# A change to a kernel

A Trainium2 kernel in raw Bass for eight cores. Each change is traced through the code before it is run; then its result is given, and at the end why.

## The inputs

From the reference program:

~~~python
kernel_name = 'mk_seq_postln_d1_jaxref_2048_e5bb43'
def setup_inputs(seed: int = 0):
    np.random.seed(seed)
    _w = jnp.asarray
    def _L0_attn_setup():
        import jax, jax.numpy as jnp
        import numpy as np
        H, KVH, DH = (16, 4, 128)
        EPS = 1e-08
        def _rmsnorm(t, gamma):
            ms = jnp.mean(t * t, axis=-1, keepdims=True)
            return t * jax.lax.rsqrt(ms + EPS) * gamma
        key = jax.random.key(seed)
        ks = jax.random.split(key, 5)
        d = H * DH
        kv_d = KVH * DH
        x = jax.random.normal(ks[0], (2, 2048, d), dtype=jnp.float32)
        Wq = jax.random.normal(ks[1], (d, d), dtype=jnp.float32) * d ** (-0.5)
        Wk = jax.random.normal(ks[2], (d, kv_d), dtype=jnp.float32) * d ** (-0.5)
        Wv = jax.random.normal(ks[3], (d, kv_d), dtype=jnp.float32) * d ** (-0.5)
        Wo = jax.random.normal(ks[4], (d, d), dtype=jnp.float32) * d ** (-0.5)
        q_gamma = jnp.ones((DH,), dtype=jnp.float32)
        k_gamma = jnp.ones((DH,), dtype=jnp.float32)
        return {'x': x, 'Wq': Wq, 'Wk': Wk, 'Wv': Wv, 'Wo': Wo, 'q_gamma': q_gamma, 'k_gamma': k_gamma}
    _L0_attn_in = _L0_attn_setup()
    def _L0_ffn_setup():
        import jax, jax.numpy as jnp
        import numpy as np
        DIM_IN = 2048
        DIM_HIDDEN = 8192
        key = jax.random.key(seed)
        k_x, k_g, k_u, k_d = jax.random.split(key, 4)
        s_in = 1.0 / np.sqrt(DIM_IN)
        s_hid = 1.0 / np.sqrt(DIM_HIDDEN)
        x = jax.random.normal(k_x, (4, 2048, DIM_IN), dtype=jnp.float32)
        w_gate = jax.random.uniform(k_g, (DIM_HIDDEN, DIM_IN), jnp.float32, -s_in, s_in)
        w_up = jax.random.uniform(k_u, (DIM_HIDDEN, DIM_IN), jnp.float32, -s_in, s_in)
        w_down = jax.random.uniform(k_d, (DIM_IN, DIM_HIDDEN), jnp.float32, -s_hid, s_hid)
        return {'x': x, 'w_gate': w_gate, 'w_up': w_up, 'w_down': w_down}
    _L0_ffn_in = _L0_ffn_setup()
    _d = {
        "L0_attn_x": _L0_attn_in["x"],
        "L0_attn_Wq": _L0_attn_in["Wq"],
        "L0_attn_Wk": _L0_attn_in["Wk"],
        "L0_attn_Wv": _L0_attn_in["Wv"],
        "L0_attn_Wo": _L0_attn_in["Wo"],
        "L0_attn_q_gamma": _L0_attn_in["q_gamma"],
        "L0_attn_k_gamma": _L0_attn_in["k_gamma"],
        "L0_ffn_w_gate": _L0_ffn_in["w_gate"],
        "L0_ffn_w_up": _L0_ffn_in["w_up"],
        "L0_ffn_w_down": _L0_ffn_in["w_down"],
    }
    _x0 = _d["L0_attn_x"]
    _d["L0_attn_x"] = jax.random.normal(jax.random.fold_in(jax.random.key(seed), 1), (2, 4096, 2048), dtype=_x0.dtype)
    del _x0
    return _d
~~~

## The kernel

This version passes the check below.

~~~python
import numpy as np
from contextlib import ExitStack
import concourse.bass as bass
import concourse.mybir as mybir
from concourse.bass_utils import run_bass_kernel_spmd
F32 = mybir.dt.float32
F16 = mybir.dt.float16
BF16 = mybir.dt.bfloat16
AX = mybir.AxisListType.X
OP = mybir.AluOpType
ACT = mybir.ActivationFunctionType
B, S, D = 2, 4096, 2048
H, KVH, DH = 16, 4, 128
HID = 8192
NT = 8
NKT = S // 128
NH = NT * H
EPS_RMS = 1e-8
EPS_LN = 1e-5
BIG = 3.0e38
PRING = 12288
TRING = 16384
def item(i):
    hg, s = i // 32, i // 4 % 8
    return hg, s, 7 - s, 4 * hg + i % 4
CH = []
NCH = []
for _i in range(NH):
    _nb = item(_i)[2] + 1
    _kb, _c = 0, 0
    while _kb < _nb:
        _w = 1 if (_nb - _kb) % 2 else 2
        CH.append((_i, _c, _kb, _w))
        _kb += _w
        _c += 1
    NCH.append(_c)
NC = len(CH)
LASTC = [max(n for n in range(NC) if CH[n][0] == i) for i in range(NH)]
MORE = [sum(NCH[j] > 2 for j in range(i + 1)) for i in range(NH)]
PTC = [sum(NCH[j] for j in range(i % 4, i + 1, 4)) for i in range(NH)]
MANY = [sum(NCH[j] > 1 for j in range(i + 1)) for i in range(NH)]
QN = 384
QD = []
_blk = 0
for _n in range(NC):
    _blk += CH[_n][3]
    _prev = QD[-1] if QD else 0
    QD.append(min(QN, int(QN * _blk / (576 * 0.95)), _prev // 16 * 16 + 16))
TM = []
for _n in range(NC):
    _q = QD[_n] - (QD[_n - 1] if _n else 0)
    _w = CH[_n][3]
    TM.append((TM[-1] if TM else 0.0) + (_w * 0.432 + 0.884 * _q if QD[_n] < QN else _w * 0.9))
def upto(times):
    return [sum(t <= TM[n] for t in times) for n in range(NC)]
def span(table, n):
    return range(table[n - 1] if n else 0, table[n])
def when_q(m):
    return TM[min(n for n in range(NC) if QD[n] >= m)]
TEND = [TM[LASTC[i]] for i in range(NH)]
NORM = upto([t + 4.0 for t in TEND])
PV0 = [0]
PVT = []
for _p in range(NH // 2):
    _k = 4 * (item(2 * _p)[2] + 1)
    _len = TEND[2 * _p + 1] - (TEND[2 * _p - 1] if _p else 0.0)
    for _j in range(_k):
        _t = TEND[2 * _p + 1] + (18.0 if _p < 52 else 13.0) + 0.6 * _len * _j / _k
        PVT.append(max(_t, PVT[-1] + (1.5 if _j == 0 else 0.0) if PVT else 0.0))
    PV0.append(PV0[-1] + _k)
VD = upto(PVT)
ZEV = [sum(PV0[p + 1] <= v for p in range(NH // 2)) for v in VD]
QEV = upto([when_q(16 * (u + 1)) for u in range(24)])
XLD = upto([when_q(16 * (u + 1)) + 0.3 for u in range(24)])
_qn = []
for _u in range(24):
    for _j in range(6):
        _qn.append(max(when_q(16 * (_u + 1)) + 5.0 + 1.2 * _j, _qn[-1] if _qn else 0.0))
QNORM = upto(_qn)
QSQ = upto([when_q(16 * (u + 1)) + 2.5 for u in range(24)])
QTR = upto([_qn[6 * u + 5] + 1.0 for u in range(24)])
WPLACE = [0, 1, 2, 3, 4, 0, 1, 2, 3, 5, 6, 4, 0, 1, 2, 3]
WNTH = [WPLACE[:k + 1].count(WPLACE[k]) for k in range(16)]
WFREE = {11: 29, 12: 30, 13: 31, 14: 32, 15: 61}
WQL = upto([60.0, TEND[31] + 20.0, TEND[31] + 50.0, when_q(4 * WFREE[11]) + 0.3,
            TEND[63] + 20.0, TEND[63] + 45.0, TEND[63] + 70.0, when_q(4 * WFREE[15]) + 0.3])
_t3 = TEND[95]
WOL = upto([_t3 + 16.0 + 12.0 * k for k in range(8)])
WOC = upto([_t3 + 16.0 + 12.0 * (k // 4) + 9.0 + 0.8 * (k % 4) for k in range(32)])
FLD = upto([when_q(QN) + 0.3 + 8.0 * k for k in range(5)])
def ring(sizes, cap):
    offs, olds, cur = [], [], 0
    for k, w in enumerate(sizes):
        if cur + w > cap:
            cur = 0
        old = [j for j in range(max(0, k - 40), k)
               if offs[j] < cur + w and cur < offs[j] + sizes[j]]
        live = []
        for j in old:
            if not any(offs[m] < offs[j] + sizes[j] and offs[j] < offs[m] + sizes[m]
                       and offs[m] <= max(offs[j], cur) and
                       offs[m] + sizes[m] >= min(offs[j] + sizes[j], cur + w)
                       for m in range(j + 1, k)):
                live.append(j)
        offs.append(cur)
        olds.append(live)
        cur += w
    return offs, olds
NF = 3
POFF, POLD = ring([512 * (item(i)[2] + 1) for i in range(NH)], PRING)
TOFF, TOLD = ring([1024 * (item(2 * p)[2] + 1) for p in range(NH // 2)], TRING)
def build_program():
    nc = bass.Bass("TRN2", target_bir_lowering=False,
                   dynamic_dma_scratch_size=2048)
    def inp(name, shape):
        return nc.dram_tensor(name, shape, F32, kind="ExternalInput").ap()
    xkv_d = inp("xkv", [8, 4, 128, 4, 512])
    xa_d = inp("xa", [8, 128, 2, 1024])
    xt_d = inp("xt", [NT, 128, 16, 128])
    xq_d = inp("xq", [NT, 128, D])
    wq_d = inp("wq", [16, 128, 4, 512])
    wkv_d = inp("wkv", [8, 128, 2, 1024])
    wo_d = inp("wo", [2, 8, 128, 2, 1024])
    wg_d = inp("wg", [64, 128, 16, 128])
    wu_d = inp("wu", [64, 128, 16, 128])
    wd_d = inp("wd", [64, 128, 4, 512])
    gq_d = inp("gq", [128, DH])
    gk_d = inp("gk", [128, DH])
    mask_d = inp("mask", [128, 512])
    eye_d = nc.inline_tensor(np.eye(128, dtype=np.float32), "eye").ap()
    out_d = nc.dram_tensor("out", [NT * 128, D], F32, kind="ExternalOutput").ap()
    TE, VE, SE, SY, GP = nc.tensor, nc.vector, nc.scalar, nc.sync, nc.gpsimd
    AT_C = 2176
    AT_QZ = AT_C + 3072
    AT_KV = AT_QZ + 32768
    AT_WQ = AT_KV + 65536
    AT_P = AT_WQ + 40960
    AT_XT = AT_P + 24576
    AT_PT = AT_XT + 16384
    AT_EX = AT_PT + 32768
    def at(name, shape, dtype, offset):
        return nc.alloc_sbuf_tensor_at(name, shape, dtype, offset=offset)
    gq = at("gq_s", [128, DH], F32, AT_C)
    gk = at("gk_s", [128, DH], F32, AT_C + 512)
    half = at("half", [128, 4], F32, AT_C + 1024)
    one = at("one", [128, 4], F32, AT_C + 1056)
    mx = at("mx", [128, 8, 4], F32, AT_C + 1088)
    el = at("el", [128, 8, 4], F32, AT_C + 1216)
    ww = at("ww", [128, 8, 4], F32, AT_C + 1344)
    jw = at("jw", [128, 8, 4], F32, AT_C + 1472)
    mm = at("mm", [128, 8], F32, AT_C + 1600)
    ll = at("ll", [128, 8], F32, AT_C + 1632)
    rl = at("rl", [128, 8], F32, AT_C + 1664)
    qs = at("qs", [128, 2, 4], F32, AT_C + 1696)
    qe = at("qe", [128, 2, 4], F32, AT_C + 1728)
    qr = at("qr", [128, 2, 4], F32, AT_C + 1760)
    ks = at("ks", [128, 2, 4], F32, AT_C + 2304)
    ke = at("ke", [128, 2, 4], F32, AT_C + 2336)
    kr = at("kr", [128, 2, 4], F32, AT_C + 2368)
    sa = at("sa", [128, 8, 2], F32, AT_C + 2400)
    sm = at("sm", [128, 8], F32, AT_C + 2464)
    nm = at("nm", [128, 8], F32, AT_C + 2496)
    sv = at("sv", [128, 8], F32, AT_C + 2528)
    se = at("se", [128, 8], F32, AT_C + 2560)
    rs = at("rs", [128, 8], F32, AT_C + 2592)
    sb = at("sb", [128, 8, 4], F32, AT_C + 2624)
    sc = at("sc", [128, 8, 2], F32, AT_C + 2752)
    qz = at("qz", [128, H, 1024], F16, AT_QZ)
    kv = at("kv", [128, KVH, 8192], F16, AT_KV)
    wqr = [at(f"wqr{i}", [128, 4, 512], F32, AT_WQ + 8192 * i if i < 5 else
              AT_KV + 8192 * (i - 5)) for i in range(7)]
    mask32 = at("mask32", [128, 512], F32, AT_EX)
    mask = at("mask_s", [128, 512], BF16, AT_EX + 2048)
    idm32 = at("idm32", [128, 128], F32, AT_EX + 3072)
    idm = at("idm", [128, 128], BF16, AT_EX + 3584)
    q16 = [at(f"q16_{i}", [128, 512], F16, AT_EX + 8192 + 1024 * i) for i in range(2)]
    def sem(name):
        return nc.alloc_semaphore(name)
    d_gam = sem("d_gam")
    d_mask = sem("d_mask")
    s_mask = sem("s_mask")
    s_one = sem("s_one")
    s_half = sem("s_half")
    s_gneg = sem("s_gneg")
    d_wq = [sem(f"d_wq{i}") for i in range(7)]
    d_qt = [sem(f"d_qt{i}") for i in range(2)]
    d_kt = [sem(f"d_kt{i}") for i in range(2)]
    d_xt = [sem(f"d_xt{i}") for i in range(2)]
    s_vev = sem("s_vev")
    s_qn = sem("s_qn")
    s_qsq = sem("s_qsq")
    s_qeps = sem("s_qeps")
    s_qr = sem("s_qr")
    s_qsc = sem("s_qsc")
    def square_q(u, src):
        p = u % 2
        if u >= 2:
            SE.wait_ge(d_qt[p], 16 * (u // 2))
            SE.wait_ge(s_qeps, u - 1)
        for j in range(4):
            sq = SE.activation(q16[p][:, 128 * j:128 * (j + 1)],
                               src[:, 128 * j:128 * (j + 1)], ACT.Square,
                               accum_out=qs[:, p, j:j + 1])
        sq.then_inc(s_qsq, 1)
    def normalise_q(j, u, src):
        p = u % 2
        if j == 0:
            GP.wait_ge(s_qsq, u + 1)
            GP.tensor_scalar(qe[:, p, :], qs[:, p, :], 1.0, DH * EPS_RMS,
                             OP.mult, OP.add).then_inc(s_qeps, 1)
            GP.wait_ge(s_qeps, u + 1)
            GP.tensor_tensor(qr[:, p, :], qe[:, p, :], half[:], op=OP.pow).then_inc(s_qr, 1)
        elif j < 5:
            if j == 1:
                GP.wait_ge(s_qr, u + 1)
            h = j - 1
            GP.tensor_scalar(src[:, 128 * h:128 * (h + 1)], src[:, 128 * h:128 * (h + 1)],
                             qr[:, p, h:h + 1], None, OP.mult).then_inc(s_qsc, 1)
        else:
            GP.wait_ge(s_qsc, 4 * u + 4)
            GP.tensor_tensor(q16[p][:].rearrange("p (a b) -> p a b", a=4),
                             src[:].rearrange("p (a b) -> p a b", a=4),
                             gq[:].unsqueeze(1).broadcast_to([128, 4, DH]),
                             op=OP.mult).then_inc(s_qn, 1)
    def transpose_q(u, hg, s):
        SY.wait_ge(s_qn, u + 1)
        SY.dma_start_transpose(qz[:, 4 * hg:4 * hg + 4, 128 * s:128 * (s + 1)],
                               q16[u % 2][:]).then_inc(d_qt[u % 2], 16)
    xs = [at(f"xs{i}", [128, 2, 1024], F32, (AT_XT if i < 2 else AT_P) + 8192 * (i % 2))
          for i in range(4)]
    x16 = [at(f"x16_{i}", [128, 16, 512], F16, AT_XT if i == 0 else AT_P) for i in range(2)]
    wkv = at("wkv_s", [128, 16, 1024], F16, AT_PT)
    stg = [at(f"stg{i}", [128, 2048], F32, AT_QZ + 8192 + 8192 * i) for i in range(3)]
    q32a = [at(f"q32a{i}", [128, 512], F32,
               (AT_WQ + 3 * 8192 if i < 4 else AT_P + 16384) + 2048 * (i % 4)) for i in range(8)]
    sqk = at("sqk", [128, 512], F32, AT_EX + 4096)
    k16 = [at(f"k16_{i}", [128, 512], F16, AT_EX + 6144 + 1024 * i) for i in range(2)]
    psa = nc.psum_tensor("psa", [128, 8, 512], F32)
    pa = psa.__enter__()
    d_a0 = [sem(f"d_a0_{i}") for i in range(2)]
    d_xa = [sem(f"d_xa{i}") for i in range(4)]
    d_stg = [sem(f"d_stg{i}") for i in range(3)]
    s_wkvc = sem("s_wkvc")
    s_xc = sem("s_xc")
    s_qa = sem("s_qa")
    s_qaev = sem("s_qaev")
    s_qaes = sem("s_qaes")
    s_kvmm = sem("s_kvmm")
    s_ksq = sem("s_ksq")
    s_kred = sem("s_kred")
    s_keps = sem("s_keps")
    s_kr = sem("s_kr")
    s_kn = sem("s_kn")
    def load_stage(m):
        if m >= 3:
            k = m - 3
            if k < 8:
                SE.wait_ge(s_wkvc, k + 1)
            else:
                SE.wait_ge(s_xc, k - 7)
        if m < 8:
            SE.dma_start(stg[m % 3][:], wkv_d[m].rearrange("p a b -> p (a b)")
                         ).then_inc(d_stg[m % 3], 16)
        else:
            SE.dma_start(stg[m % 3][:],
                         xkv_d[(m - 8) // 4, (m - 8) % 4].rearrange("p a b -> p (a b)")
                         ).then_inc(d_stg[m % 3], 16)
    def cast_x(k):
        kb, c = k // 4, k % 4
        VE.wait_ge(d_stg[(k + 8) % 3], 16 * ((k + 8) // 3 + 1))
        if kb < 2 and c == 0:
            VE.wait_ge(s_qa, 6 if kb == 0 else 8)
        if kb >= 2 and c == 0:
            VE.wait_ge(s_kvmm, 4 * (kb - 1))
        VE.tensor_copy(x16[kb % 2][:, 4 * c:4 * c + 4, :],
                       stg[(k + 8) % 3][:]).then_inc(s_xc, 1)
    def front_sync():
        for dc in range(2):
            SY.dma_start(wqr[0][:, dc, :], wq_d[0, :, dc, :]).then_inc(d_a0[dc], 16)
            SY.dma_start(xs[0][:, dc, :], xa_d[0, :, dc, :]).then_inc(d_a0[dc], 16)
        SY.dma_start(wqr[0][:, 2:4, :], wq_d[0, :, 2:4, :]).then_inc(d_wq[0], 16)
        SY.dma_start(xs[1][:], xa_d[1]).then_inc(d_xa[1], 16)
        SY.dma_start(gq[:], gq_d).then_inc(d_gam, 16)
        SY.dma_start(gk[:], gk_d).then_inc(d_gam, 16)
        for b in range(2, 8):
            if b % 2 == 0:
                SY.dma_start(wqr[b // 2][:], wq_d[b // 2]).then_inc(d_wq[b // 2], 16)
            if b >= 4:
                SY.wait_ge(s_qa, b - 3)
            SY.dma_start(xs[b % 4][:], xa_d[b]).then_inc(d_xa[b % 4], 16)
        SY.dma_start(mask32[:], mask_d).then_inc(d_mask, 16)
        SY.dma_start(idm32[:], eye_d).then_inc(d_mask, 16)
        for kt in range(NKT):
            SY.wait_ge(s_kn, kt + 1)
            SY.dma_start_transpose(kv[:, :, 128 * kt:128 * (kt + 1)],
                                   k16[kt % 2][:]).then_inc(d_kt[kt % 2], 16)
            if kt < 8:
                transpose_q(kt, 0, kt)
    def front_scalar():
        SE.wait_ge(d_a0[1], 32)
        for m in range(3):
            load_stage(m)
        for m in range(8):
            SE.wait_ge(d_stg[m % 3], 16 * (m // 3 + 1))
            SE.copy(wkv[:, 2 * m:2 * m + 2, :], stg[m % 3][:]).then_inc(s_wkvc, 1)
            load_stage(m + 3)
        for m in range(11, 15):
            load_stage(m)
        SE.wait_ge(s_qa, 8)
        for j in range(4, 8):
            SE.copy(q32a[j][:], pa[:, j, :]).then_inc(s_qaes, 1)
        for kt in range(NKT):
            SE.wait_ge(s_kvmm, kt + 1)
            if kt >= 1:
                SE.wait_ge(s_kred, kt)
            SE.activation(sqk[:], pa[:, 2 * (kt % 4), :], ACT.Square).then_inc(s_ksq, 1)
            SE.copy(kv[:, :, 4096 + 128 * kt:4096 + 128 * (kt + 1)],
                    pa[:, 2 * (kt % 4) + 1, :]).then_inc(s_vev, 1)
            if kt < 8:
                if kt < 4:
                    SE.wait_ge(s_qaev, kt + 1)
                else:
                    SE.wait_ge(s_qaes, kt - 3)
                square_q(kt, q32a[kt])
            if 15 + kt < 40:
                load_stage(15 + kt)
            if kt in (9, 13, 17, 21):
                b = 4 + (kt - 9) // 4
                SE.dma_start(wqr[WPLACE[b]][:], wq_d[b]).then_inc(d_wq[WPLACE[b]], 16)
            if kt in (28, 29):
                SE.dma_start(xt[kt - 28][:], xt_d[kt - 28]).then_inc(d_xt[kt - 28], 16)
    def front_vector():
        VE.memset(half[:], -0.5).then_inc(s_half, 1)
        VE.memset(one[:], -1.0).then_inc(s_one, 1)
        VE.wait_ge(d_gam, 32)
        VE.tensor_scalar(gq[:], gq[:], -1.0, None, op0=OP.mult).then_inc(s_gneg, 1)
        for k in range(4):
            cast_x(k)
        VE.wait_ge(d_mask, 32)
        VE.tensor_copy(mask[:], mask32[:])
        VE.tensor_copy(idm[:], idm32[:]).then_inc(s_mask, 1)
        VE.wait_ge(s_qa, 8)
        for j in range(4):
            VE.tensor_copy(q32a[j][:], pa[:, j, :]).then_inc(s_qaev, 1)
        for kt in range(NKT):
            if 4 + kt < 32:
                cast_x(4 + kt)
            p = kt % 2
            VE.wait_ge(s_ksq, kt + 1)
            VE.tensor_reduce(ks[:, p, :], sqk[:].rearrange("p (a b) -> p a b", a=4),
                             axis=AX, op=OP.add).then_inc(s_kred, 1)
            VE.wait_ge(s_kr, kt + 1)
            if kt >= 2:
                VE.wait_ge(d_kt[p], 16 * (kt // 2))
            for h in range(4):
                ap = VE.scalar_tensor_tensor(k16[p][:, 128 * h:128 * (h + 1)],
                                             pa[:, 2 * (kt % 4), 128 * h:128 * (h + 1)],
                                             kr[:, p, h:h + 1], gk[:],
                                             op0=OP.mult, op1=OP.mult)
            ap.then_inc(s_kn, 1)
    def front_gpsimd():
        GP.wait_ge(s_half, 1)
        GP.wait_ge(s_one, 1)
        GP.wait_ge(s_gneg, 1)
        for kt in range(NKT):
            p = kt % 2
            GP.wait_ge(s_kred, kt + 1)
            GP.tensor_scalar(ke[:, p, :], ks[:, p, :], 1.0 / DH, EPS_RMS,
                             OP.mult, OP.add).then_inc(s_keps, 1)
            GP.wait_ge(s_keps, kt + 1)
            GP.tensor_tensor(kr[:, p, :], ke[:, p, :], half[:], op=OP.pow).then_inc(s_kr, 1)
            if kt < 8:
                for j in range(6):
                    normalise_q(j, kt, q32a[kt])
    def front_tensor():
        for dc in range(16):
            b = dc // 2
            if dc < 2:
                TE.wait_ge(d_a0[dc], 32)
            if dc == 2:
                TE.wait_ge(d_wq[0], 16)
            if dc >= 4 and dc % 4 == 0:
                TE.wait_ge(d_wq[dc // 4], 16)
            if dc >= 2 and dc % 2 == 0:
                TE.wait_ge(d_xa[b % 4], 16 * (b // 4 + (0 if b == 4 else 1)))
            for s in range(NT):
                mq = TE.matmul(pa[:, s, :], xs[b % 4][:, dc % 2, 128 * s:128 * (s + 1)],
                               wqr[dc // 4][:, dc % 4, :], start=(dc == 0), stop=(dc == 15))
            if dc % 2 == 1:
                mq.then_inc(s_qa, 1)
        for kt in range(NKT):
            kb, j, o = kt // 4, kt % 4, 2 * (kt % 4)
            if j == 0:
                TE.wait_ge(s_xc, 4 * (kb + 1))
            if kt == 0:
                TE.wait_ge(s_wkvc, 8)
                TE.wait_ge(s_qaev, 2)
            if kt == 1:
                TE.wait_ge(s_qaev, 4)
            if kt == 2:
                TE.wait_ge(s_qaes, 2)
            if kt == 3:
                TE.wait_ge(s_qaes, 4)
            if kt >= 4:
                TE.wait_ge(s_kn, kt - 3)
                TE.wait_ge(s_vev, kt - 3)
            for dc in range(16):
                TE.matmul(pa[:, o, :], x16[kb % 2][:, dc, 128 * j:128 * (j + 1)],
                          wkv[:, dc, 0:512], start=(dc == 0), stop=(dc == 15))
                mk = TE.matmul(pa[:, o + 1, :], x16[kb % 2][:, dc, 128 * j:128 * (j + 1)],
                               wkv[:, dc, 512:1024], start=(dc == 0), stop=(dc == 15))
            mk.then_inc(s_kvmm, 1)
    xt = [at(f"xt{i}", [128, 16, 128], F32, AT_XT + 8192 * i) for i in range(2)]
    front_sync()
    front_scalar()
    front_vector()
    front_gpsimd()
    front_tensor()
    psa.__exit__(None, None, None)
    pr = at("pr", [128, PRING], F16, AT_P)
    pt = at("pt", [128, TRING], F16, AT_PT)
    q32 = [at(f"q32_{i}", [128, 512], F32, AT_EX + 4096 + 2048 * i) for i in range(2)]
    f = at("f", [128, NT, D], F32, AT_WQ)
    woa = at("woa", [128, 16, 1024], F16, AT_KV)
    wob = at("wob", [128, 16, 1024], F16, AT_KV + 32768)
    wst = [at(f"wst{i}", [128, 2048], F32, AT_KV + 32768 + 8192 * i) for i in range(2)]
    ctx_c = ExitStack()
    pss = [ctx_c.enter_context(nc.psum_tensor(f"pss{i}", [128, 1024], F32)) for i in range(3)]
    psv = ctx_c.enter_context(nc.psum_tensor("psv", [128, 512], F32))
    psq = ctx_c.enter_context(nc.psum_tensor("psq", [128, 512], F32))
    d_pt = [sem(f"d_pt{i}") for i in range(4)]
    d_wst = [sem(f"d_wst{i}") for i in range(2)]
    d_f = [sem(f"d_f{i}") for i in range(8)]
    s_sc = sem("s_sc")
    s_min = sem("s_min")
    s_mm = sem("s_mm")
    s_exp = sem("s_exp")
    s_ww = sem("s_ww")
    s_ll = sem("s_ll")
    s_jw = sem("s_jw")
    s_jv = sem("s_jv")
    s_rl = sem("s_rl")
    s_nrm = sem("s_nrm")
    s_pv = sem("s_pv")
    s_zev = sem("s_zev")
    s_qb = sem("s_qb")
    s_qe = sem("s_qe")
    s_woa = sem("s_woa")
    s_o = sem("s_o")
    s_or = sem("s_or")
    def q_matmul(m):
        u, dc = m // 16, m % 16
        idx = 4 * (1 + u // 8) + dc // 4
        if dc == 0:
            TE.wait_ge(d_xt[u % 2], 16 * (u // 2 + 1))
            if u == 0:
                TE.wait_ge(s_kn, NKT)
                TE.wait_ge(s_vev, NKT)
            if u > 0:
                TE.wait_ge(s_qe, u)
        if dc % 4 == 0 and u % 8 == 0:
            TE.wait_ge(d_wq[WPLACE[idx]], 16 * WNTH[idx])
        mq = TE.matmul(psq[:], xt[u % 2][:, dc, :], wqr[WPLACE[idx]][:, dc % 4, :],
                       start=(dc == 0), stop=(dc == 15))
        if dc % 4 == 3:
            mq.then_inc(s_qb, 1)
    def v_matmul(v):
        p = max(q for q in range(NH // 2) if PV0[q] <= v)
        kt = v - PV0[p]
        hg, s, g, _ = item(2 * p)
        if kt == 0:
            TE.wait_ge(d_pt[2 * p % 4], 16 * PTC[2 * p])
            TE.wait_ge(d_pt[(2 * p + 1) % 4], 16 * PTC[2 * p + 1])
            if p > 0:
                TE.wait_ge(s_zev, p)
            else:
                TE.wait_ge(s_vev, NKT)
        mv = TE.matmul(psv[:, 0:256], kv[:, hg, 4096 + 128 * kt:4096 + 128 * (kt + 1)],
                       pt[:, TOFF[p] + 256 * kt:TOFF[p] + 256 * (kt + 1)],
                       start=(kt == 0), stop=(kt == 4 * g + 3))
        if kt == 4 * g + 3:
            mv.then_inc(s_pv, 1)
    def first_half(banks, m):
        s, h, j = m // 32, m % 32 // 2, m % 2
        if m % 32 == 0:
            TE.wait_ge(s_zev, 2 * (24 + s) + 2)
            if s == 0:
                TE.wait_ge(s_exp, NC)
            if s == 3:
                TE.wait_ge(s_zev, 64)
            if s >= 4:
                TE.wait_ge(s_or, s - 3)
        mo = TE.matmul(banks[s % 4][:, 512 * j:512 * (j + 1)], qz[:, h, 128 * s:128 * (s + 1)],
                       woa[:, h, 512 * j:512 * (j + 1)], start=(h == 0), stop=(h == H - 1))
        if m % 32 == 31:
            mo.then_inc(s_o, 1)
    def add_rows(banks, a, s):
        sl = f[:, s, 1024 * a:1024 * (a + 1)]
        VE.wait_ge(s_o, 8 * a + s + 1)
        if a == 0:
            VE.wait_ge(d_f[s], 16)
        VE.scalar_tensor_tensor(sl, sl, 2.0, banks[s % 4][:], op0=OP.mult, op1=OP.add,
                                accum_out=sa[:, s, a:a + 1]).then_inc(s_or, 1)
    def joint_tensor():
        TE.wait_ge(s_mask, 1)
        for n in range(NC):
            i, c, kb, nb = CH[n]
            hg, s, g, h = item(i)
            if n < 3:
                TE.wait_ge(s_kn, NKT - 3 + n)
                TE.wait_ge(s_vev, NKT - 3 + n)
            if n == 3:
                TE.wait_ge(s_kn, NKT)
                TE.wait_ge(s_vev, NKT)
            if n >= 3:
                TE.wait_ge(s_exp, n - 2)
            if i == 0:
                TE.wait_ge(d_kt[0], 32 * (kb + nb))
                TE.wait_ge(d_kt[1], 32 * (kb + nb))
            if c == 0 and i % 4 == 0:
                TE.wait_ge(d_qt[i // 4 % 2], 16 * (i // 8 + 1))
            for j in range(nb):
                diagonal = kb + j == g
                ms = TE.matmul(pss[n % 3][:, 512 * j:512 * (j + 1)],
                               qz[:, h, 128 * s:128 * (s + 1)],
                               kv[:, hg, 512 * (kb + j):512 * (kb + j + 1)],
                               start=True, stop=not diagonal)
                if diagonal:
                    ms = TE.matmul(pss[n % 3][:, 512 * j:512 * (j + 1)], idm[:], mask[:],
                                   start=False, stop=True)
            ms.then_inc(s_sc, 1)
            for v in span(VD, n):
                v_matmul(v)
            for m in span(QD, n):
                q_matmul(m)
        left = sum(PV0[p] >= VD[-1] for p in range(NH // 2))
        done = 0
        TE.wait_ge(s_woa, 32)
        for v in range(VD[-1], PV0[-1]):
            if v in PV0:
                ahead = 32 * NF * (PV0.index(v) - (NH // 2 - left) + 1) // left
                for m in range(done, ahead):
                    first_half(pss, m)
                done = ahead
            v_matmul(v)
    def normalise_p(i):
        g = item(i)[2]
        VE.wait_ge(s_rl, i + 1)
        o = POFF[i]
        for n in range(LASTC[i] - NCH[i] + 1, LASTC[i] + 1):
            _, c, kb, nb = CH[n]
            sl = pr[:, o + 512 * kb:o + 512 * (kb + nb)]
            if NCH[i] > 1:
                VE.tensor_scalar(sl, sl, ww[:, i % 8, c:c + 1], rl[:, i % 8:i % 8 + 1],
                                 op0=OP.mult, op1=OP.mult).then_inc(s_nrm, 1)
            else:
                VE.tensor_scalar(sl, sl, rl[:, i % 8:i % 8 + 1], None,
                                 op0=OP.mult).then_inc(s_nrm, 1)
    def values_out(p):
        hg, s, g, h = item(2 * p)
        SE.wait_ge(s_pv, p + 1)
        SE.copy(qz[:, h:h + 2, 128 * s:128 * (s + 1)], psv[:, 0:256]).then_inc(s_zev, 1)
    def joint_vector():
        for n in range(NC):
            i, c, kb, nb = CH[n]
            k = i % 8
            last = c == NCH[i] - 1
            VE.wait_ge(s_sc, n + 1)
            VE.tensor_reduce(mx[:, k, c:c + 1], pss[n % 3][:, 0:512 * nb],
                             axis=AX, op=OP.min).then_inc(s_min, 1)
            if last:
                if c > 0:
                    VE.wait_ge(s_min, n + 1)
                    VE.tensor_reduce(mm[:, k:k + 1], mx[:, k, 0:c + 1],
                                     axis=AX, op=OP.min).then_inc(s_mm, 1)
            for j in span(NORM, n):
                normalise_p(j)
        for j in range(NORM[-1], NH):
            normalise_p(j)
        for s in range(NF):
            add_rows(pss, 0, s)
    def joint_scalar():
        for n in range(NC):
            i, c, kb, nb = CH[n]
            k = i % 8
            for p in span(ZEV, n):
                values_out(p)
            for u in span(QEV, n):
                SE.wait_ge(s_qb, 4 * (u + 1))
                if u >= 2:
                    SE.wait_ge(s_qn, 8 + u - 1)
                SE.copy(q32[u % 2][:], psq[:]).then_inc(s_qe, 1)
            if c == 0:
                for j in POLD[i]:
                    SE.wait_ge(d_pt[j % 4], 16 * PTC[j])
            SE.wait_ge(s_min, n + 1)
            SE.activation(pr[:, POFF[i] + 512 * kb:POFF[i] + 512 * (kb + nb)],
                          pss[n % 3][:, 0:512 * nb], ACT.Exp, bias=mx[:, k, c:c + 1],
                          scale=-1.0, accum_out=el[:, k, c:c + 1]).then_inc(s_exp, 1)
            if c > 0 and c == NCH[i] - 1:
                SE.wait_ge(s_mm, MANY[i])
                SE.activation(ww[:, k, 0:c + 1], mx[:, k, 0:c + 1], ACT.Exp,
                              bias=mm[:, k:k + 1], scale=-1.0).then_inc(s_ww, 1)
            for u in span(QSQ, n):
                SE.wait_ge(s_qe, u + 1)
                square_q(8 + u, q32[u % 2])
            for u in span(XLD, n):
                if u + 2 < 24:
                    SE.dma_start(xt[u % 2][:], xt_d[(u + 2) % 8]).then_inc(d_xt[u % 2], 16)
            for w in span(WQL, n):
                idx = 8 + w
                if idx == 10:
                    SE.wait_ge(s_pv, 16)
                if idx > 10:
                    SE.wait_ge(s_qb, WFREE[idx])
                SE.dma_start(wqr[WPLACE[idx]][:], wq_d[idx]).then_inc(d_wq[WPLACE[idx]], 16)
            for w in span(WOL, n):
                if w >= 2:
                    SE.wait_ge(s_woa, 4 * (w - 1))
                if w == 1:
                    SE.wait_ge(s_pv, 48)
                SE.dma_start(wst[w % 2][:], wo_d[0, w].rearrange("p a b -> p (a b)")
                             ).then_inc(d_wst[w % 2], 16)
            for s in span(FLD, n):
                if s == 0:
                    SE.wait_ge(s_qb, 96)
                SE.dma_start(f[:, s, :], xq_d[s]).then_inc(d_f[s], 16)
        for s in range(FLD[-1], 5):
            SE.dma_start(f[:, s, :], xq_d[s]).then_inc(d_f[s], 16)
        for p in range(ZEV[-1], NH // 2):
            values_out(p)
    def joint_gpsimd():
        for n in range(NC):
            i, c, kb, nb = CH[n]
            k = i % 8
            if c == NCH[i] - 1:
                if c > 0:
                    GP.wait_ge(s_ww, MANY[i])
                    GP.tensor_tensor(jw[:, k, 0:c + 1], ww[:, k, 0:c + 1], el[:, k, 0:c + 1],
                                     op=OP.mult).then_inc(s_jw, 1)
                    GP.wait_ge(s_jw, MANY[i])
                    if c == 3:
                        GP.tensor_tensor(jw[:, k, 0:2], jw[:, k, 0:2], jw[:, k, 2:4],
                                         op=OP.add).then_inc(s_jv, 1)
                    if c == 2:
                        GP.tensor_tensor(jw[:, k, 0:1], jw[:, k, 0:1], jw[:, k, 2:3],
                                         op=OP.add).then_inc(s_jv, 1)
                    if c >= 2:
                        GP.wait_ge(s_jv, MORE[i])
                    GP.tensor_tensor(ll[:, k:k + 1], jw[:, k, 0:1], jw[:, k, 1:2],
                                     op=OP.add).then_inc(s_ll, 1)
                    GP.wait_ge(s_ll, MANY[i])
                    GP.tensor_tensor(rl[:, k:k + 1], ll[:, k:k + 1], one[:, 0:1],
                                     op=OP.pow).then_inc(s_rl, 1)
                else:
                    GP.wait_ge(s_exp, n + 1)
                    GP.tensor_tensor(rl[:, k:k + 1], el[:, k, 0:1], one[:, 0:1],
                                     op=OP.pow).then_inc(s_rl, 1)
            for m in span(QNORM, n):
                normalise_q(m % 6, 8 + m // 6, q32[m // 6 % 2])
            for m in span(WOC, n):
                w, j = m // 4, m % 4
                if j == 0:
                    GP.wait_ge(d_wst[w % 2], 16 * (w // 2 + 1))
                GP.tensor_copy(woa[:, 2 * w + j // 2, 512 * (j % 2):512 * (j % 2 + 1)],
                               wst[w % 2][:, 512 * j:512 * (j + 1)]).then_inc(s_woa, 1)
    def transpose_p(i):
        p = i // 2
        g = item(i)[2]
        if i % 2 == 0 and TOLD[p]:
            SY.wait_ge(s_pv, max(TOLD[p]) + 1)
        if i >= 4:
            SY.wait_ge(d_pt[i % 4], 16 * PTC[i - 4])
        dst = pt[:, TOFF[p]:TOFF[p] + 1024 * (g + 1)].rearrange(
            "p (k h q) -> p k h q", h=2, q=128)
        for n in range(LASTC[i] - NCH[i] + 1, LASTC[i] + 1):
            _, c, kb, nb = CH[n]
            SY.wait_ge(s_nrm, n + 1)
            SY.dma_start_transpose(dst[:, 4 * kb:4 * (kb + nb), i % 2, :],
                                   pr[:, POFF[i] + 512 * kb:POFF[i] + 512 * (kb + nb)]
                                   ).then_inc(d_pt[i % 4], 16)
    def joint_sync():
        SY.wait_ge(s_vev, NKT)
        for n in range(NC):
            for i in span(NORM, n):
                transpose_p(i)
            for u in span(QTR, n):
                transpose_q(8 + u, 1 + u // 8, u % 8)
        for i in range(NORM[-1], NH):
            transpose_p(i)
    joint_sync()
    joint_scalar()
    joint_vector()
    joint_gpsimd()
    joint_tensor()
    ctx_c.close()
    yT = at("yT", [128, 16, 1024], F16, AT_PT)
    ost = [at(f"ost{i}", [128, 2048], F32, AT_PT + 8192 * i) for i in range(4)]
    y16 = [at(f"y16_{i}", [128, D], F16, AT_EX + 4096 * i) for i in range(2)]
    fst = [at(f"fst{i}", [128, 2048], F32, AT_KV + 8192 * i) for i in range(4)]
    wg16 = [at(f"wg16_{i}", [128, 16, 128], F16, AT_XT + 8192 * i) for i in range(2)]
    wu16 = [at(f"wu16_{i}", [128, 16, 128], F16, AT_XT + 8192 * i + 4096) for i in range(2)]
    ctx_d = ExitStack()
    pso = [ctx_d.enter_context(nc.psum_tensor(f"pso{i}", [128, 1024], F32)) for i in range(4)]
    d_ost = [sem(f"d_ost{i}") for i in range(4)]
    d_yt = [sem(f"d_yt{i}") for i in range(2)]
    d_fst = [sem(f"d_fst{i}") for i in range(4)]
    s_wob = sem("s_wob")
    s_sum = sem("s_sum")
    s_nm = sem("s_nm")
    s_var = sem("s_var")
    s_veps = sem("s_veps")
    s_rs = sem("s_rs")
    s_y = sem("s_y")
    s_y16 = sem("s_y16")
    s_wc = sem("s_wc")
    s_wdc = sem("s_wdc")
    def place_gu(n, up):
        return (2 * n if n < 2 else 3 * n - 1) + up
    def place_d(q):
        return 3 * q + 4 if q < 62 else 190 + q - 62
    ORDER = {}
    for _m in range(64):
        ORDER[place_gu(_m, 0)] = (wg_d, _m)
        ORDER[place_gu(_m, 1)] = (wu_d, _m)
        ORDER[place_d(_m)] = (wd_d, _m)
    def load_ffn(k):
        if k >= 4:
            kind, m = ORDER[k - 4]
            if kind is wd_d:
                SY.wait_ge(s_wdc, m + 1)
            else:
                SY.wait_ge(s_wc, 2 * m + (2 if kind is wu_d else 1))
        kind, m = ORDER[k]
        SY.dma_start(fst[k % 4][:], kind[m].rearrange("p a b -> p (a b)")
                     ).then_inc(d_fst[k % 4], 16)
    def cast_gu(n):
        if n >= 2:
            SE.wait_ge(s_up, n - 1)
        for up in range(2):
            k = place_gu(n, up)
            SE.wait_ge(d_fst[k % 4], 16 * (k // 4 + 1))
            SE.copy((wu16 if up else wg16)[n % 2][:], fst[k % 4][:]).then_inc(s_wc, 1)
    def out_sync():
        SY.wait_ge(s_pv, 64)
        for b in range(4):
            SY.dma_start(ost[b][:], wo_d[1, b].rearrange("p a b -> p (a b)")
                         ).then_inc(d_ost[b], 16)
        for j in range(4):
            SY.wait_ge(d_pt[j], 16 * PTC[NH - 4 + j])
        for s in range(5, 8):
            SY.dma_start(f[:, s, :], xq_d[s]).then_inc(d_f[s], 16)
        for b in range(4, 8):
            SY.wait_ge(s_wob, b - 3)
            SY.dma_start(ost[b % 4][:], wo_d[1, b].rearrange("p a b -> p (a b)")
                         ).then_inc(d_ost[b % 4], 16)
        SY.wait_ge(s_o, 8)
        for k in range(4):
            load_ffn(k)
        SY.wait_ge(s_wob, 8)
        for s in range(NT):
            SY.wait_ge(s_y16, s + 1)
            SY.dma_start_transpose(yT[:, :, 128 * s:128 * (s + 1)],
                                   y16[s % 2][:]).then_inc(d_yt[s % 2], 16)
            if s >= 4:
                load_ffn(s)
    def out_tensor():
        for m in range(32 * NF, 32 * NT):
            first_half(pso, m)
        TE.wait_ge(s_wob, 8)
        for s in range(NT):
            TE.wait_ge(s_or, 8 + s - 3)
            for h in range(H):
                for j in range(2):
                    mo = TE.matmul(pso[s % 4][:, 512 * j:512 * (j + 1)],
                                   qz[:, h, 128 * s:128 * (s + 1)],
                                   wob[:, h, 512 * j:512 * (j + 1)],
                                   start=(h == 0), stop=(h == H - 1))
            mo.then_inc(s_o, 1)
    def out_vector():
        for a in range(2):
            for s in range(0 if a else NF, NT):
                add_rows(pso, a, s)
                if a == 1:
                    VE.wait_ge(s_rs, s + 1)
                    VE.tensor_scalar(f[:, s, :], f[:, s, :], nm[:, s:s + 1], rs[:, s:s + 1],
                                     op0=OP.add, op1=OP.mult).then_inc(s_y, 1)
    def out_gpsimd():
        for s in range(NT):
            GP.wait_ge(s_or, 8 + s + 1)
            GP.tensor_tensor(sm[:, s:s + 1], sa[:, s, 0:1], sa[:, s, 1:2],
                             op=OP.add).then_inc(s_sum, 1)
            GP.wait_ge(s_sum, s + 1)
            GP.tensor_scalar(nm[:, s:s + 1], sm[:, s:s + 1], -1.0 / D, 0.0,
                             OP.mult, OP.add).then_inc(s_nm, 1)
            GP.wait_ge(s_var, s + 1)
            GP.tensor_scalar(se[:, s:s + 1], sv[:, s:s + 1], 1.0 / D, EPS_LN,
                             OP.mult, OP.add).then_inc(s_veps, 1)
            GP.wait_ge(s_veps, s + 1)
            GP.tensor_tensor(rs[:, s:s + 1], se[:, s:s + 1], half[:, 0:1],
                             op=OP.pow).then_inc(s_rs, 1)
    def out_scalar():
        SE.wait_ge(s_pv, 64)
        for b in range(8):
            SE.wait_ge(d_ost[b % 4], 16 * (b // 4 + 1))
            SE.copy(wob[:, 2 * b:2 * b + 2, :], ost[b % 4][:]).then_inc(s_wob, 1)
        for s in range(NT):
            SE.wait_ge(s_nm, s + 1)
            if s >= 2:
                SE.wait_ge(d_yt[s % 2], 16 * (s // 2))
            SE.activation(y16[s % 2][:], f[:, s, :], ACT.Square, bias=nm[:, s:s + 1],
                          accum_out=sv[:, s:s + 1]).then_inc(s_var, 1)
            if s in (2, 4):
                cast_gu((s - 2) // 2)
            SE.wait_ge(s_y, s + 1)
            SE.copy(y16[s % 2][:], f[:, s, :]).then_inc(s_y16, 1)
    s_up = sem("s_up")
    out_sync()
    out_scalar()
    out_vector()
    out_gpsimd()
    out_tensor()
    ctx_d.close()
    gated = at("gated", [128, 16, 1024], F16, AT_QZ)
    wd16 = [at(f"wd16_{i}", [128, 8, 512], F16, AT_KV + 32768 + 8192 * i if i < 4 else AT_EX)
            for i in range(5)]
    gsil = at("gsil", [128, 1024], F16, AT_EX + 8192)
    jf = at("jf", [128, D], F32, AT_XT)
    ctx_e = ExitStack()
    psg = [ctx_e.enter_context(nc.psum_tensor("psg0", [128, 1024], F32))]
    psu = [ctx_e.enter_context(nc.psum_tensor("psu0", [128, 1024], F32))]
    psg.append(ctx_e.enter_context(nc.psum_tensor("psg1", [128, 1024], F32)))
    psu.append(ctx_e.enter_context(nc.psum_tensor("psu1", [128, 1024], F32)))
    d_out = [sem(f"d_out{i}") for i in range(2)]
    s_gate = sem("s_gate")
    s_silu = sem("s_silu")
    s_mult = sem("s_mult")
    s_down = sem("s_down")
    s_facc = sem("s_facc")
    s_fsum = sem("s_fsum")
    s_fsm = sem("s_fsm")
    s_fnm = sem("s_fnm")
    s_fvar = sem("s_fvar")
    s_feps = sem("s_feps")
    s_frs = sem("s_frs")
    s_fo = sem("s_fo")
    def banks(n):
        return n % 2 if n < 8 else 0
    def psd(m):
        return (psg if m % 4 < 2 else psu)[1][:, 512 * (m % 2):512 * (m % 2 + 1)]
    def ffn_sync():
        for k in range(8, 192):
            load_ffn(k)
        for t in range(NT):
            SY.wait_ge(s_fo, t + 1)
            SY.dma_start(out_d[128 * (7 - t):128 * (8 - t), :], f[:, t, :]
                         ).then_inc(d_out[t % 2], 16)
        SY.wait_ge(d_out[0], 64)
        SY.wait_ge(d_out[1], 64)
    def ffn_scalar():
        for n in range(64):
            if 2 <= n + 1 < 64:
                cast_gu(n + 1)
            SE.wait_ge(s_gate, n + 1)
            if n > 0:
                SE.wait_ge(s_mult, n)
            SE.activation(gsil[:], psg[banks(n)][:], ACT.Silu).then_inc(s_silu, 1)
        SE.wait_ge(s_up, 64)
        for t in range(NT):
            SE.wait_ge(s_fnm, t + 1)
            SE.activation(jf[:], f[:, t, :], ACT.Square, bias=nm[:, t:t + 1],
                          accum_out=sv[:, t:t + 1]).then_inc(s_fvar, 1)
    def project(ps, w16, n, a):
        for dc in range(16):
            mp = TE.matmul(ps[:, 512 * a:512 * (a + 1)], w16[n % 2][:, dc, :],
                           yT[:, dc, 512 * a:512 * (a + 1)], start=(dc == 0), stop=(dc == 15))
        return mp
    def down(m, e, d, t):
        if m >= 4:
            TE.wait_ge(s_facc, m - 3)
        for j in range(8):
            md = TE.matmul(psd(m), gated[:, (8 * e + j) % 16, 128 * t:128 * (t + 1)],
                           wd16[(4 * e + d) % 5][:, j, :], start=(j == 0), stop=(j == 7))
        md.then_inc(s_down, 1)
    def ffn_tensor():
        TE.wait_ge(s_or, 16)
        TE.wait_ge(d_yt[0], 32)
        TE.wait_ge(d_yt[1], 32)
        TE.wait_ge(s_wc, 2)
        project(psg[0], wg16, 0, 0)
        project(psu[0], wu16, 0, 0)
        TE.wait_ge(s_wc, 4)
        project(psg[1], wg16, 1, 0)
        project(psu[1], wu16, 1, 0)
        TE.wait_ge(d_yt[0], 64)
        TE.wait_ge(d_yt[1], 64)
        project(psg[0], wg16, 0, 1).then_inc(s_gate, 1)
        project(psu[0], wu16, 0, 1).then_inc(s_up, 1)
        project(psg[1], wg16, 1, 1).then_inc(s_gate, 1)
        project(psu[1], wu16, 1, 1).then_inc(s_up, 1)
        for n in range(2, 64):
            p = banks(n)
            prev = n - 2 if n <= 8 else n - 1
            TE.wait_ge(s_wc, 2 * n + 2)
            TE.wait_ge(s_silu, prev + 1)
            project(psg[p], wg16, n, 0)
            project(psg[p], wg16, n, 1).then_inc(s_gate, 1)
            TE.wait_ge(s_mult, prev + 1)
            project(psu[p], wu16, n, 0)
            project(psu[p], wu16, n, 1).then_inc(s_up, 1)
            if n >= 8:
                e, d = n // 8 - 1, n % 8 // 2
                TE.wait_ge(s_mult, 8 * e + 8)
                TE.wait_ge(s_wdc, 2 * (4 * e + d) + 2)
                for t in range(4):
                    down(4 * (n - 8) + t, e, d, 4 * (n % 2) + t)
        TE.wait_ge(s_mult, 64)
        TE.wait_ge(s_wdc, 64)
        for t in range(NT):
            for d in range(4):
                down(224 + 4 * t + d, 7, d, t)
    def cast_d(q):
        k, blk = place_d(q), q // 2
        VE.wait_ge(d_fst[k % 4], 16 * (k // 4 + 1))
        if blk == 4 and q % 2 == 0:
            VE.wait_ge(d_yt[0], 64)
            VE.wait_ge(d_yt[1], 64)
        VE.tensor_copy(wd16[blk % 5][:, 4 * (q % 2):4 * (q % 2) + 4, :],
                       fst[k % 4][:]).then_inc(s_wdc, 1)
    def ffn_vector():
        VE.wait_ge(s_o, 16)
        for n in range(64):
            cast_d(n)
            VE.wait_ge(s_silu, n + 1)
            VE.wait_ge(s_up, n + 1)
            VE.tensor_mul(gated[:, n % 16, :], gsil[:], psu[banks(n)][:]).then_inc(s_mult, 1)
            if n >= 8:
                d = n % 8 // 2
                for t in range(4):
                    m = 4 * (n - 8) + t
                    sl = f[:, 4 * (n % 2) + t, 512 * d:512 * (d + 1)]
                    VE.wait_ge(s_down, m + 1)
                    VE.tensor_add(sl, sl, psd(m)).then_inc(s_facc, 1)
        for t in range(NT):
            for d in range(4):
                m = 224 + 4 * t + d
                sl = f[:, t, 512 * d:512 * (d + 1)]
                VE.wait_ge(s_down, m + 1)
                VE.scalar_tensor_tensor(sl, sl, 1.0, psd(m), op0=OP.mult, op1=OP.add,
                                        accum_out=sb[:, t, d:d + 1]).then_inc(s_facc, 1)
                if d == 2 and t > 0:
                    last_norm(t - 1)
        last_norm(NT - 1)
    def last_norm(t):
        VE.wait_ge(s_frs, t + 1)
        VE.tensor_scalar(f[:, t, :], f[:, t, :], nm[:, t:t + 1], rs[:, t:t + 1],
                         op0=OP.add, op1=OP.mult).then_inc(s_fo, 1)
    def ffn_gpsimd():
        for t in range(NT):
            GP.wait_ge(s_facc, 224 + 4 * t + 4)
            GP.tensor_tensor(sc[:, t, :], sb[:, t, 0:2], sb[:, t, 2:4],
                             op=OP.add).then_inc(s_fsum, 1)
            GP.wait_ge(s_fsum, t + 1)
            GP.tensor_tensor(sm[:, t:t + 1], sc[:, t, 0:1], sc[:, t, 1:2],
                             op=OP.add).then_inc(s_fsm, 1)
            GP.wait_ge(s_fsm, t + 1)
            GP.tensor_scalar(nm[:, t:t + 1], sm[:, t:t + 1], -1.0 / D, 0.0,
                             OP.mult, OP.add).then_inc(s_fnm, 1)
            GP.wait_ge(s_fvar, t + 1)
            GP.tensor_scalar(se[:, t:t + 1], sv[:, t:t + 1], 1.0 / D, EPS_LN,
                             OP.mult, OP.add).then_inc(s_feps, 1)
            GP.wait_ge(s_feps, t + 1)
            GP.tensor_tensor(rs[:, t:t + 1], se[:, t:t + 1], half[:, 0:1],
                             op=OP.pow).then_inc(s_frs, 1)
    ffn_sync()
    ffn_scalar()
    ffn_vector()
    ffn_gpsimd()
    ffn_tensor()
    ctx_e.close()
    return nc
def kernel(L0_attn_x, L0_attn_Wq, L0_attn_Wk, L0_attn_Wv, L0_attn_Wo,
           L0_attn_q_gamma, L0_attn_k_gamma,
           L0_ffn_w_gate, L0_ffn_w_up, L0_ffn_w_down):
    def arr(a):
        return np.asarray(a, dtype=np.float32)
    def lay(a, shape, order):
        return np.ascontiguousarray(a.reshape(shape).transpose(order))
    x = arr(L0_attn_x)
    wq = lay(arr(L0_attn_Wq), (4, 4, 128, 4, 512), (3, 0, 2, 1, 4)).reshape(16, 128, 4, 512)
    wkv = np.concatenate([arr(L0_attn_Wk), arr(L0_attn_Wv)], axis=1)
    wkv = lay(wkv, (8, 2, 128, 1024), (0, 2, 1, 3))
    wo = lay(arr(L0_attn_Wo), (8, 2, 128, 2, 1024), (3, 0, 2, 1, 4))
    wg = lay(arr(L0_ffn_w_gate), (64, 128, 16, 128), (0, 3, 2, 1))
    wu = lay(arr(L0_ffn_w_up), (64, 128, 16, 128), (0, 3, 2, 1))
    wd = lay(arr(L0_ffn_w_down), (4, 512, 8, 2, 4, 128), (2, 0, 3, 5, 4, 1)
             ).reshape(64, 128, 4, 512)
    gq = np.ascontiguousarray(np.broadcast_to(arr(L0_attn_q_gamma), (128, DH)))
    gk = np.ascontiguousarray(np.broadcast_to(arr(L0_attn_k_gamma), (128, DH)))
    xkv = [lay(x[b], (8, 512, 4, 4, 128), (0, 2, 4, 3, 1)) for b in range(B)]
    in_maps = []
    metas = []
    for c in range(8):
        b = c % 2
        tpos = [4 * (7 - s) + c // 2 for s in range(NT)]
        rows = np.stack([x[b][128 * t:128 * (t + 1)] for t in tpos])
        xa = lay(rows, (1024, 8, 2, 128), (1, 3, 2, 0))
        xt = lay(rows, (NT, 128, 16, 128), (0, 3, 2, 1))
        mask = np.where(np.arange(512)[None, :] <= 128 * (c // 2) + np.arange(128)[:, None],
                        0.0, BIG).astype(np.float32)
        in_maps.append({
            "xkv": xkv[b], "xa": xa, "xt": xt, "xq": rows,
            "wq": wq, "wkv": wkv, "wo": wo, "wg": wg, "wu": wu, "wd": wd,
            "gq": gq, "gk": gk, "mask": mask,
        })
        metas.append((b, tpos))
    nc = build_program()
    res = run_bass_kernel_spmd(nc, in_maps, core_ids=list(range(8)))
    out = np.empty((B, S, D), dtype=np.float32)
    for c in range(8):
        b, tpos = metas[c]
        o = res.results[c]["out"]
        for s in range(NT):
            t = tpos[s]
            out[b, 128 * t:128 * (t + 1), :] = o[128 * (7 - s):128 * (8 - s), :]
    return out
~~~

## The check

Each version is built for the chip and then run in the instruction-level simulator with its race detector on. The run must end, and the outputs must be finite and agree with the reference within bounds. A version can fail by a data race, a semaphore race, a deadlock, NaN or inf, wrong values, a read of memory that it has not written, or a refusal by the build. The simulator fills memory that was never written with NaN and refuses most reads of bytes that still belong to an earlier tile.

## Change 1, to the kernel above

~~~diff
--- before.py
+++ after.py
@@ -18,7 +18,7 @@
 EPS_RMS = 1e-8
 EPS_LN = 1e-5
 BIG = 3.0e38
-PRING = 12288
+PRING = 16384
 TRING = 16384
 def item(i):
     hg, s = i // 32, i // 4 % 8
@@ -79,15 +79,16 @@
 QNORM = upto(_qn)
 QSQ = upto([when_q(16 * (u + 1)) + 2.5 for u in range(24)])
 QTR = upto([_qn[6 * u + 5] + 1.0 for u in range(24)])
-WPLACE = [0, 1, 2, 3, 4, 0, 1, 2, 3, 5, 6, 4, 0, 1, 2, 3]
+WPLACE = [0, 1, 2, 3, 0, 1, 2, 3, 4, 5, 0, 1, 2, 3, 0, 1]
 WNTH = [WPLACE[:k + 1].count(WPLACE[k]) for k in range(16)]
-WFREE = {11: 29, 12: 30, 13: 31, 14: 32, 15: 61}
-WQL = upto([60.0, TEND[31] + 20.0, TEND[31] + 50.0, when_q(4 * WFREE[11]) + 0.3,
-            TEND[63] + 20.0, TEND[63] + 45.0, TEND[63] + 70.0, when_q(4 * WFREE[15]) + 0.3])
+WFREE = {10: 29, 11: 30, 12: 31, 13: 32, 14: 63, 15: 64}
+WQL = upto([TEND[31] + 15.0, TEND[31] + 35.0, when_q(4 * WFREE[10]) + 0.3,
+            when_q(4 * WFREE[11]) + 0.3, TEND[63] + 20.0, TEND[63] + 45.0,
+            when_q(4 * WFREE[14]) + 0.3, when_q(4 * WFREE[15]) + 0.3])
 _t3 = TEND[95]
-WOL = upto([_t3 + 16.0 + 12.0 * k for k in range(8)])
-WOC = upto([_t3 + 16.0 + 12.0 * (k // 4) + 9.0 + 0.8 * (k % 4) for k in range(32)])
-FLD = upto([when_q(QN) + 0.3 + 8.0 * k for k in range(5)])
+WOL = upto([_t3 + 16.0 + 18.0 * k for k in range(8)])
+WOC = upto([_t3 + 16.0 + 18.0 * (k // 4) + 9.0 + 0.8 * (k % 4) for k in range(32)])
+FLD = upto([when_q(QN) + 0.3 + 8.0 * k for k in range(4)])
 def ring(sizes, cap):
     offs, olds, cur = [], [], 0
     for k, w in enumerate(sizes):
@@ -167,8 +168,8 @@
     sc = at("sc", [128, 8, 2], F32, AT_C + 2752)
     qz = at("qz", [128, H, 1024], F16, AT_QZ)
     kv = at("kv", [128, KVH, 8192], F16, AT_KV)
-    wqr = [at(f"wqr{i}", [128, 4, 512], F32, AT_WQ + 8192 * i if i < 5 else
-              AT_KV + 8192 * (i - 5)) for i in range(7)]
+    wqr = [at(f"wqr{i}", [128, 4, 512], F32, AT_WQ + 8192 * i if i < 4 else
+              AT_KV + 8192 * (i - 4)) for i in range(6)]
     mask32 = at("mask32", [128, 512], F32, AT_EX)
     mask = at("mask_s", [128, 512], BF16, AT_EX + 2048)
     idm32 = at("idm32", [128, 128], F32, AT_EX + 3072)
@@ -326,6 +327,8 @@
                 load_stage(15 + kt)
             if kt in (9, 13, 17, 21):
                 b = 4 + (kt - 9) // 4
+                if b == 7:
+                    SE.wait_ge(s_qn, 8)
                 SE.dma_start(wqr[WPLACE[b]][:], wq_d[b]).then_inc(d_wq[WPLACE[b]], 16)
             if kt in (28, 29):
                 SE.dma_start(xt[kt - 28][:], xt_d[kt - 28]).then_inc(d_xt[kt - 28], 16)
@@ -417,7 +420,7 @@
     front_gpsimd()
     front_tensor()
     psa.__exit__(None, None, None)
-    pr = at("pr", [128, PRING], F16, AT_P)
+    pr = at("pr", [128, PRING], F16, AT_P - 8192)
     pt = at("pt", [128, TRING], F16, AT_PT)
     q32 = [at(f"q32_{i}", [128, 512], F32, AT_EX + 4096 + 2048 * i) for i in range(2)]
     f = at("f", [128, NT, D], F32, AT_WQ)
@@ -609,9 +612,9 @@
                     SE.dma_start(xt[u % 2][:], xt_d[(u + 2) % 8]).then_inc(d_xt[u % 2], 16)
             for w in span(WQL, n):
                 idx = 8 + w
-                if idx == 10:
+                if idx == 8:
                     SE.wait_ge(s_pv, 16)
-                if idx > 10:
+                if idx >= 10:
                     SE.wait_ge(s_qb, WFREE[idx])
                 SE.dma_start(wqr[WPLACE[idx]][:], wq_d[idx]).then_inc(d_wq[WPLACE[idx]], 16)
             for w in span(WOL, n):
@@ -625,7 +628,7 @@
                 if s == 0:
                     SE.wait_ge(s_qb, 96)
                 SE.dma_start(f[:, s, :], xq_d[s]).then_inc(d_f[s], 16)
-        for s in range(FLD[-1], 5):
+        for s in range(FLD[-1], 4):
             SE.dma_start(f[:, s, :], xq_d[s]).then_inc(d_f[s], 16)
         for p in range(ZEV[-1], NH // 2):
             values_out(p)
@@ -748,7 +751,7 @@
                          ).then_inc(d_ost[b], 16)
         for j in range(4):
             SY.wait_ge(d_pt[j], 16 * PTC[NH - 4 + j])
-        for s in range(5, 8):
+        for s in range(4, 8):
             SY.dma_start(f[:, s, :], xq_d[s]).then_inc(d_f[s], 16)
         for b in range(4, 8):
             SY.wait_ge(s_wob, b - 3)
~~~

### Trace

1. The diff, in order.
- `PRING` 12288→16384: `POFF` and `POLD` are recomputed.
- `WPLACE` now has six slots. `WFREE` and `WQL` are retimed; `WQL`'s first entry becomes `TEND[31] + 15.0`.
- `WOL` and `WOC` are spaced at 18. `FLD` has 4 entries.
- `wqr` has six buffers, numbers 4 and 5 at `AT_KV` and `AT_KV+8192`.
- The front load of b=7 gains a wait on `s_qn` 8.
- `pr` starts at `AT_P - 8192`.
- `idx == 8` now waits `s_pv` 16, and `idx >= 10` waits `s_qb`.
- Loads of `f`: 0..3 on the scalar queue, 4..7 in `out_sync`.

2. Space. AT_WQ=103552, AT_P=144512, AT_XT=169088. `pr` runs from 136320 for 32768 bytes and ends at 169088, exactly at `xt`. `wqr[0..3]` occupy 103552..136320, so they do not meet `pr`. `f[:,4,:]` is 136320..144512, inside `pr`; its load now follows the `d_pt` waits in `out_sync`, which end all reads of `pr`. The old `wqr[4]` bytes have no other reader. The layout is sound.

3. Front loads. Blocks 4..7 go to slots 0..3. Does b=7 into slot 3 overwrite `q32a[0..3]`, which lie at AT_WQ+24576? It waits `s_qn` 8, the end of the GpSimd reads for u=7, and `s_qn` reaches 8 only after all eight units. GpSimd needs `s_qsq` 8, issued by the scalar queue at kt=7, well before kt=21. Slots 0..2 follow `SE.wait_ge(s_qa, 8)`. Closed.

4. Slot reuse. `s_qb` after unit u, quarter r, is 4u+r+1. Last reads: block 4 at 29, 5 at 30, 6 at 31, 7 at 32; block 10 (u=15, r=2) at 63; block 11 at 64. `WFREE` holds exactly these. `WNTH` gives 2 for blocks 4..7, 1 for 8 and 9, 3 for 10..13, 4 for 14 and 15, matching the `d_wq` increments of 16. No race here.

5. Slots 4 and 5 lie on K and V of head group 0. `SE.wait_ge(s_pv, 16)` means that pairs 0..15 are finished, which also implies the scores of items 0..31. Block 9 follows on the same queue. The bytes are protected. Question: can the wait be met where it stands, at the first chunk n with `TM[n] >= TEND[31] + 15.0`?

6. Chunk times after item 31. Blocks per s in head group 0 are 32, 28, 24, 20, 16, 12, 8, 4, so item 31 ends at block 144. `QD` = int(0.70175·blk): 144→101, 146→102, 148→103, 150→105, 152→106, 154→108, 156→109, 158→110, 160→112, 162→113, 164→115. Items 32 and 33 have four chunks of width 2 each; a chunk takes 0.864+0.884q. With T=`TEND[31]`, the ends are T+1.748, 3.496, 6.128, 7.876, 10.508, 12.256, 14.004, 16.636, 18.384, 21.016. The eighth chunk (call it n0, T+16.636) is the first at or past T+15. `span(WQL, n0)` therefore issues w=0, idx 8, with its wait.

7. What must `s_pv` 16 have behind it? Pair 15 in `v_matmul` does `TE.wait_ge(s_zev, p)` with p=15. The fifteenth `s_zev` comes from `values_out(14)` on the scalar queue, in `span(ZEV, n)` at the top of the chunk where pair 14's last matmul is scheduled.

8. `PVT` for the last pairs. Block ends and `QD`: 126→88, 132→92, 134→94, 136→95, 138→96, 140→98, 141→98, 142→99, 143→100, 144→101.
- Items 30, 31: 1.316 each, so `TEND[29]`=T−2.632.
- Items 28, 29: 0.432+1.316, so `TEND[27]`=T−4.380.
- Items 26, 27: 1.748+2.632, len 4.380, so `TEND[25]`=T−8.760.
- Pair 12's last is T−8.760+18+0.6·4.380·7/8 = T+11.54. Pair 11 ends near T+8.23, so its push of 1.5 does not alter that last time.
- Pair 13 starts at T+13.62 and its last is T−4.380+18+2.300 = T+15.92.
- Pair 14's own time would be T+15.37, but j=0 takes `PVT[-1] + 1.5` = T+17.42; its later three remain at T+17.42.
- Pair 15 starts at T+18.92 and ends at T+19.18.

9. Placement. Pair 13 (T+15.92) is within n0. Pair 14 (T+17.42) exceeds 16.636 and falls in n0+1 (18.384). Pair 15 falls in n0+2 (21.016). So `ZEV[n0]` counts pairs 0..13 only, and `values_out(14)` is in the scalar program at n0+1.

10. Following the machine. The scalar queue finishes the exponential of chunk n0, so `s_exp` is n0+1, and then stands on `s_pv` ≥ 16. The tensor queue may run on: its `s_exp` wait admits chunks to n0+3. At n0+1 it issues pair 14, giving `s_pv` 15. At n0+2 it meets pair 15 and waits `s_zev` 15. `s_zev` is 14, because `values_out(14)` stands after the blocked wait in scalar program order. Scalar waits for tensor and tensor for scalar, and no other engine increments either semaphore.

11. Does a rounding slip undo this? Pair 14 is about 0.78 past n0's end, and T+15 is about 1.0 past the seventh chunk; both margins are far above float error. In the old list, the entries counted by T+23.1 released idx 10 with the same `s_pv` wait after n0+2, by which point `values_out(14)` had already been passed. This agrees with the earlier version finishing.

12. The remaining hunks. `WOL` and `WOC` keep their `s_woa` and `d_wst` waits; `FLD` keeps `s_qb` 96. `POLD` is derived from the ring for the larger capacity. None of these can be reached before the stop.

13. The cycle follows from program order and static tables, whatever the timing of engines or DMAs. No earlier race was found. The forecast is a deadlock in the joint phase, at the load of weight block 8.

Verdict before the run: it deadlocks (chance of passing: 4 in 100).

### Result

The version deadlocked.

~~~text
DeadlockException: Deadlock detected!
simulate(): machine quiescent with 5 timeline(s) still parked — deadlock:
  Core 0: PE waits for ACT, ACT waits for PE.
  Core 0: PE is stuck at I-7902 (EventSemaphore, just before kernel.py:481): s_zev (Sem170) is 14 and must be >= 15. ACT I-3563 (TensorCopy, kernel.py:565) would add 1, but comes 3 instructions after I-3560, where ACT is stuck; 49 more instructions would add to it.
  Core 0: ACT is stuck at I-3560 (EventSemaphore, just before kernel.py:619): s_pv (Sem169) is 15 and must be >= 16. PE I-7906 (Matmult, kernel.py:481) would add 1, but comes 4 instructions after I-7902, where PE is stuck; 48 more instructions would add to it.
  Core 0: DVE is stuck at I-5124 (EventSemaphore, just before kernel.py:572): s_sc (Sem159) is 90 and must be >= 91. PE I-7911 (Matmult, kernel.py:527) would add 1, but comes 9 instructions after I-7902, where PE is stuck; 229 more instructions would add to it.
  Core 0: PL is stuck at I-6333 (EventSemaphore, just before kernel.py:210): s_qsq (Sem121) is 14 and must be >= 15. ACT I-3587 (Activation, kernel.py:202) would add 1, but comes 27 instructions after I-3560, where ACT is stuck; 17 more instructions would add to it.
  Core 0: SP is stuck at I-2527 (EventSemaphore, just before kernel.py:682): s_pv (Sem169) is 15 and must be >= 16. PE I-7906 (Matmult, kernel.py:481) would add 1, but comes 4 instructions after I-7902, where PE is stuck; 48 more instructions would add to it.
~~~

## Trying a fix

Steps 9 and 10 found it: ACT's s_pv 16 stands before the copy that raises s_zev from 14 to 15, which PE needs. Moving block 8 to T+20 puts that copy first. Likewise, 18-spacing puts WOC's last four copies beyond the last chunk, starving s_woa 32; 16 fits.

~~~diff
--- before.py
+++ after.py
@@ -83,10 +83,10 @@
 WNTH = [WPLACE[:k + 1].count(WPLACE[k]) for k in range(16)]
 WFREE = {10: 29, 11: 30, 12: 31, 13: 32, 14: 63, 15: 64}
-WQL = upto([TEND[31] + 15.0, TEND[31] + 35.0, when_q(4 * WFREE[10]) + 0.3,
+WQL = upto([TEND[31] + 20.0, TEND[31] + 35.0, when_q(4 * WFREE[10]) + 0.3,
             when_q(4 * WFREE[11]) + 0.3, TEND[63] + 20.0, TEND[63] + 45.0,
             when_q(4 * WFREE[14]) + 0.3, when_q(4 * WFREE[15]) + 0.3])
 _t3 = TEND[95]
-WOL = upto([_t3 + 16.0 + 18.0 * k for k in range(8)])
-WOC = upto([_t3 + 16.0 + 18.0 * (k // 4) + 9.0 + 0.8 * (k % 4) for k in range(32)])
+WOL = upto([_t3 + 16.0 + 16.0 * k for k in range(8)])
+WOC = upto([_t3 + 16.0 + 16.0 * (k // 4) + 9.0 + 0.8 * (k % 4) for k in range(32)])
 FLD = upto([when_q(QN) + 0.3 + 8.0 * k for k in range(4)])
 def ring(sizes, cap):
~~~

Block 8 moves to n0+2, after values_out(14) at n0+1, so PE can finish pair 15. TM ends near _t3+147; the old last copies stood at 151 to 153.4, the new ones end at 139.4, so s_woa reaches 32. No wait or address changes. The remaining risk is a race in the new six-slot layout or larger pr ring; the recount of both finds none. Chance of passing: 88 in 100.

The patched version passed the check.

The run confirms both moves together (simulator only, not run on a chip). It does not test the `WOL` and `WOC` hunk alone: no run reached that shortage, which rests on arithmetic. The patch cures the cycle by program order. It gives up two chunks of earliness for block 8 and part of the wider spacing; `TEND[31] + 17.0`, one chunk after n0, would also put `values_out(14)` first.

## Why change 1 failed

The rule comes from the code: each engine's stream meets its waits in order. Before the change, `upto` counted entries by time, so its third count, and with it idx 10, came at `when_q(4 * WFREE[11]) + 0.3`, in the twelfth chunk after item 31. `upto` also drops times past the last `TM`. A chip would hang too (not run); the Trainium skill's page on debugging hangs lists unsatisfiable semaphore waits as a cause.

The trace in hindsight. The forecast of a deadlock was right, by the real cause: steps 6 to 10 gave the placement and both counts. Step 11 is right about the older version: idx 10 came after n0+2. Step 12 is false in one clause: "None of these can be reached before the stop" does not hold for `POLD`, because item 4 already reuses the bytes of item 0 in the ring of 16384 and waits on `d_pt`. Those waits were met, and the verdict did not rest on that clause. Step 12 also checked the waits of `WOL` and `WOC` but not whether all 32 copies are issued; by the recount, four were not. The chunk ends, the 0.78 margin and the pair times hold. The patched version shows that the layout and slot reuse of steps 2 to 4 pass the simulator.

To carry over. When a statically timed load with a blocking wait is moved earlier on an in-order queue, check that every instruction on that same queue which the awaited count depends on is still placed before the wait. When timed work is moved later, check that all of it still falls within the schedule or is issued after the loop, as the leftover loads of `FLD` and copies of `ZEV` are.
